# A change to a kernel

A Trainium2 kernel in raw Bass for eight cores. Each change is traced through the code before it is run; then its result is given, and at the end why.

## The inputs

From the reference program:

~~~python
kernel_name = 'mk_sandwich_d1_jaxref_1024_f1374e'
def setup_inputs(seed: int = 0):
    np.random.seed(seed)
    _w = jnp.asarray
    def _L0_attn_setup():
        import math
        import jax, jax.numpy as jnp
        import numpy as np
        D_MODEL = 1024
        N_HEADS = 16
        D_K = D_MODEL // N_HEADS
        EPS = 1e-06
        def _kernel_feats(data, P):
            norm = 1.0 / math.sqrt(math.sqrt(D_K))
            proj = jnp.einsum('bhnd,fd->bhnf', data * norm, P)
            return jax.nn.relu(proj) + 1e-06
        key = jax.random.key(seed)
        ks = jax.random.split(key, 10)
        B, N = (4, 8192)
        s = 1.0 / math.sqrt(D_MODEL)
        inp = {'x': jax.random.normal(ks[0], (B, N, D_MODEL), jnp.float32), 'Wq': jax.random.normal(ks[1], (D_MODEL, D_MODEL), jnp.float32) * s, 'bq': jnp.zeros((D_MODEL,), jnp.float32), 'Wk': jax.random.normal(ks[2], (D_MODEL, D_MODEL), jnp.float32) * s, 'bk': jnp.zeros((D_MODEL,), jnp.float32), 'Wv': jax.random.normal(ks[3], (D_MODEL, D_MODEL), jnp.float32) * s, 'bv': jnp.zeros((D_MODEL,), jnp.float32), 'Wo': jax.random.normal(ks[4], (D_MODEL, D_MODEL), jnp.float32) * s, 'bo': jnp.zeros((D_MODEL,), jnp.float32), 'P': jax.random.normal(ks[5], (D_K, D_K), jnp.float32)}
        return inp
    _L0_attn_in = _L0_attn_setup()
    def _L0_ffn_setup():
        import jax, jax.numpy as jnp
        import numpy as np
        MANT_BITS = 8
        _PWL_X = jnp.linspace(-4.0, 4.0, 33, dtype=jnp.float32)
        _PWL_Y = 0.5 * _PWL_X * (1.0 + jax.lax.erf(_PWL_X / jnp.sqrt(jnp.float32(2.0))))
        def float2fix(x, mantissa_bits):
            s = jnp.float32(2.0 ** mantissa_bits)
            q = jnp.round(x * s) / s
            return x + jax.lax.stop_gradient(q - x)
        def pwlin_gelu_basic(x, mantissa_bits_in, mantissa_bits_out):
            xq = float2fix(x, mantissa_bits_in)
            y = jnp.interp(xq, _PWL_X, _PWL_Y)
            y = jnp.where(xq > 4.0, xq, jnp.where(xq < -4.0, jnp.float32(0.0), y))
            return float2fix(y, mantissa_bits_out)
        key = jax.random.key(seed)
        k_x, k_w1, k_b1, k_w2, k_b2 = jax.random.split(key, 5)
        dim, ff_dim = (1024, 4096)
        B, S = (32, 512)
        sc1 = 1.0 / np.sqrt(dim)
        sc2 = 1.0 / np.sqrt(ff_dim)
        return {'x': jax.random.normal(k_x, (B, S, dim), dtype=jnp.float32), 'w1': jax.random.uniform(k_w1, (dim, ff_dim), jnp.float32, -sc1, sc1), 'b1': jax.random.uniform(k_b1, (ff_dim,), jnp.float32, -sc1, sc1), 'w2': jax.random.uniform(k_w2, (ff_dim, dim), jnp.float32, -sc2, sc2), 'b2': jax.random.uniform(k_b2, (dim,), jnp.float32, -sc2, sc2)}
    _L0_ffn_in = _L0_ffn_setup()
    _d = {
        "L0_attn_x": _L0_attn_in["x"],
        "L0_attn_Wq": _L0_attn_in["Wq"],
        "L0_attn_bq": _L0_attn_in["bq"],
        "L0_attn_Wk": _L0_attn_in["Wk"],
        "L0_attn_bk": _L0_attn_in["bk"],
        "L0_attn_Wv": _L0_attn_in["Wv"],
        "L0_attn_bv": _L0_attn_in["bv"],
        "L0_attn_Wo": _L0_attn_in["Wo"],
        "L0_attn_bo": _L0_attn_in["bo"],
        "L0_attn_P": _L0_attn_in["P"],
        "L0_ffn_w1": _L0_ffn_in["w1"],
        "L0_ffn_b1": _L0_ffn_in["b1"],
        "L0_ffn_w2": _L0_ffn_in["w2"],
        "L0_ffn_b2": _L0_ffn_in["b2"],
    }
    _x0 = _d["L0_attn_x"]
    _d["L0_attn_x"] = jax.random.normal(jax.random.fold_in(jax.random.key(seed), 1), (32, 2048, 1024), dtype=_x0.dtype)
    del _x0
    return _d
~~~

## The kernel

This version passes the check below. Parts that the changes do not touch are left out, as marked.

~~~python
import contextlib
import numpy as np
import ml_dtypes
import concourse.bass as bass
import concourse.mybir as mybir
from concourse.bass_utils import run_bass_kernel_spmd
F32 = mybir.dt.float32
BF16 = mybir.dt.bfloat16
I32 = mybir.dt.int32
AF = mybir.ActivationFunctionType
ALU = mybir.AluOpType
BFNP = ml_dtypes.bfloat16
AX = mybir.AxisListType.X
B, N, D, H, DK, FF = 32, 2048, 1024, 16, 64, 4096
NCORES = 8
BCORE = B // NCORES
NT = BCORE * N // 128
NBLK = NT // 2
NQ = 8
# ... lines 20 to 26 stand in the diff
MAGIC = 49152.0
def build_program():
    nc = bass.Bass("TRN2", target_bir_lowering=False)
    def inp(name, shape, dt=F32):
        return nc.dram_tensor(name, shape, dt, kind="ExternalInput").ap()
    xin = inp("xin", [BCORE, N, D])
    wq_n = inp("wq_n", [D, D])
    wk_n = inp("wk_n", [D, D])
    wv_t = inp("wv_t", [D, D])
# ... lines 36 to 47 left out
    yout = nc.dram_tensor("yout", [BCORE, N, D], F32, kind="ExternalOutput").ap()
    qscr = nc.dram_tensor("qscr", [NBLK, 256, D], BF16).ap()
    mscr = nc.dram_tensor("mscr", [BCORE, 128, 8 * D], BF16).ap()
# ... lines 51 to 55 left out
    with es:
        sems = {}
        def sem(name):
            if name not in sems:
                sems[name] = es.enter_context(nc.semaphore("s_" + name))
            return sems[name]
        base = 16512
        KB = 1024
        def sb(name, kb, cols, dt):
            off = base + int(kb * KB)
            return nc.alloc_sbuf_tensor_at(name, [128, cols], dt, offset=off, align_bytes=32)[:]
# ... lines 67 to 76 left out
        wv = sb("wv", 80, 8 * D, BF16)
        stk = sb("stk", 96, 8 * D, BF16)
        wqp = sb("wqp", 96, 8 * D, BF16)
        wo = sb("wo", 112, 8 * D, BF16)
        xr = [sb(f"xr{i}", k, D, F32) for i, k in enumerate((128, 132, 136, 140, 156, 160))]
        xn = [sb(f"xn{i}", 144 + 2 * i, D, BF16) for i in range(2)]
        xnT = [sb(f"xnT{i}", k, D, BF16).rearrange("p (c j) -> p c j", j=128)
               for i, k in enumerate((158, 152, 154, *range(0, 28, 2), 172.25, 148, 150, 156))]
# ... lines 85 to 93 stand in the diff
        kvs = sb("kvs", 190.25, 8 * 129, F32).rearrange("p (c j) -> p c j", j=129)
        kvb = sb("kvb", 194.5, D, BF16).rearrange("p (c j) -> p c j", j=128)
        kvT = sb("kvT", 196.5, D, BF16)
        ksbc = sb("ksbc", 198.5, D, BF16)
        mst = [sb(f"mst{i}", 200.5 + 2 * i, D, BF16) for i in range(2)]
        mskb = sb("mskb", 205, 128, BF16)
        pbb = sb("pbb", 205.25, 128, BF16)
        pbf = sb("pbf", 205.5, 128, F32)
# ... lines 102 to 105 left out
        qc = sb("qc", 207.375, 16, F32)
        den = [sb(f"den{i}", 207.4375 + i / 16, 16, F32) for i in range(2)]
        rden = [sb(f"rden{i}", 207.5625 + i / 16, 16, F32) for i in range(2)]
        msb = sb("msb", 64, 8 * D, BF16)
        w2r = [sb(f"w2r{i}", k, 2 * D, BF16) for i, k in enumerate((80, 84, 88, 92, 190.25, 104))]
        rr = [sb(f"rr{i}", 96 + 4 * i, D, F32) for i in range(2)]
        y0b = [sb(f"y0b{i}", 112 + 4 * i, D, F32) for i in range(2)]
        y1b = sb("y1b", 120, D, F32)
        kbuf = [sb(f"kbuf{i}", k, D, I32) for i, k in enumerate((124, 200.5))]
        jbi = sb("jbi", 148, D, I32)
        jbf = jbi.bitcast(F32)
        segb = sb("segb", 168.25, D, I32)
        qf = [sb(f"qf{i}", k, 8 * 256, BF16).rearrange("p (c j) -> p c j", j=256)
# ... lines 119 to 124 stand in the diff
        bot = sb("bot", 152, D, F32)
        b2t = sb("b2t", 194.5, D, F32)
        idb = sb("idb", 204.5, 128, BF16)
        one = sb("one", 204.75, 128, BF16)
        mv = sb("mv", 206, 2 * NT, F32)
        rsA = sb("rsA", 206.5, NT, F32)
        st = sb("st", 206.75, 96, F32)
        b1s = sb("b1s", 207.125, 32, F32)
# ... lines 133 to 136 left out
        bk = [es.enter_context(nc.psum_tensor(f"bk{i}", [128, 512], F32)) for i in range(8)]
        bk = [b[:] for b in bk]
        psT = bk[4].bitcast(BF16)
        FB = [bk[2], bk[3]]
        HB = [bk[6], bk[7]]
        ACC = [bk[0], bk[1], bk[4], bk[5]]
# ... lines 143 to 148 left out
        def m_stored(s, c):
            return 16 * (4 * s + c // 2 + 1)
        def m_evicted(s, c, hf):
            if s == BCORE - 1:
                return sem("me_s"), 24 + 2 * c + hf + 1
            return sem("me_v" if hf else "me_s"), 8 * s + c + 1
        def q_banks(r):
            if r < TAIL or r % 2:
# ... lines 157 to 169 stand in the diff
        @block.tensor
        def _(pe):
            def transpose_x(t):
                pe.wait_ge(sem("xn"), t + 1)
                if t:
                    pe.wait_ge(sem("te"), t)
                for c in range(8):
                    i = pe.transpose(psT[:, c * 128:c * 128 + 128],
                                     in_=xn[t % 2][:, c * 128:c * 128 + 128], identity=idb)
                i.then_inc(sem("tp"), 1)
            def fold_k(n):
# ... lines 181 to 189 left out
                for c in range(4):
                    o = (hf * 4 + c) * D + d * 128
                    i = pe.matmul(bk[n % 4][:, c * 128:c * 128 + 128], lhsT=stk[:, o:o + 128], rhs=pbb,
                                  start=(c == 0), stop=(c == 3))
                i.then_inc(sem("foldmm"), 1)
            def fold_q(n):
# ... lines 196 to 201 left out
                for c in range(4):
                    o = (hf * 4 + c) * D + d * 128
                    i = pe.matmul(bk[4][:, c * 128:c * 128 + 128], lhsT=stq[:, o:o + 128], rhs=pbb,
                                  start=(c == 0), stop=(c == 3))
                i.then_inc(sem("foldqmm"), 1)
            def k_proj(t):
                for hf in range(2):
# ... lines 209 to 216 left out
                    if t >= 18:
                        pe.wait_ge(sem("qe"), 2 * (t - 18) + hf + 1)
                    elif t:
                        pe.wait_ge(sem("ka"), 2 * (t - 1) + hf + 1)
                    for d in range(8):
                        i = pe.matmul(bk[hf], lhsT=xnT[t % 21][:, d, :],
# ... lines 223 to 225 left out
            def v_proj(t):
                for hf in range(2):
# ... lines 228 to 232 left out
                    elif t == 0:
                        pass
                    elif s >= 0 and u == 1:
                        pe.wait_ge(sem("kso"), 2 * s + hf + 1)
                    elif s >= 0 and 5 <= u < 13:
# ... lines 238 to 240 left out
                    for d in range(8):
                        i = pe.matmul(bk[2 + hf], lhsT=xnT[t % 21][:, d, :],
# ... lines 243 to 245 left out
            def q_proj(r):
                if r == 0:
                    pe.wait_ge(sem("foldQ"), 16)
                for hf in range(2):
                    pe.wait_ge(sem("qseed"), 2 * r + hf + 1)
                    for d in range(8):
                        i = pe.matmul(bk[q_banks(r)[hf]], lhsT=xnT[r % 21][:, d, :],
                                      rhs=wqp[:, d * D + hf * 512:d * D + hf * 512 + 512],
                                      start=False, stop=(d == 7), skip_group_check=True)
                    i.then_inc(sem("qmm"), 1)
            def kv_acc(t):
# ... lines 257 to 264 left out
                for c in range(8):
                    b = bk[5 + c // 3]
# ... lines 267 to 270 left out
                i.then_inc(sem("kvmm"), 1)
            def ksum_bc(s, t):
                if s < BCORE - 1:
                    pe.wait_ge(sem("ve"), 2 * t + 2)
                pe.wait_ge(sem("dg"), s + 1)
                for hf in range(2):
                    pe.matmul(bk[(2 if s < BCORE - 1 else 4) + hf], lhsT=one,
                              rhs=kvb[:, 4 * hf:4 * hf + 4, :], start=True, stop=True).then_inc(sem("ksmm"), 1)
            def kv_transpose(s):
                pe.wait_ge(sem("mk"), s + 1)
                if s == BCORE - 1:
                    pe.wait_ge(sem("kso"), 2 * BCORE)
                if s:
                    pe.wait_ge(sem("kvT"), s)
                else:
                    pe.wait_ge(sem("te"), 8)
                for c in range(8):
                    i = pe.transpose(psT[:, c * 128:c * 128 + 128], in_=kvb[:, c, :], identity=idb)
                i.then_inc(sem("kvtmm"), 1)
            def m_mm(s, c, t):
                for hf in range(2):
                    if c == 0 and hf == 0:
                        pe.wait_ge(sem("kvT"), s + 1)
                        if s == 0:
                            pe.wait_ge(sem("cw"), 24)
                    if s < BCORE - 1:
                        pe.wait_ge(sem("ve"), 2 * t + hf + 1)
                    elif c:
                        pe.wait_ge(*m_evicted(s, c - 1, hf))
                    i = pe.matmul(bk[(2 if s < BCORE - 1 else 4) + hf], lhsT=kvT[:, c * 128:c * 128 + 128],
                                  rhs=wo[:, c * D + hf * 512:c * D + hf * 512 + 512], start=True, stop=True)
                    i.then_inc(sem("mmm"), 1)
# ... lines 303 to 315 left out
            def w1_mm(g, a):
# ... lines 317 to 323 left out
                if g == 0:
                    pe.wait_ge(sem("qe"), 2 * (NT - 4) + a + 1)
# ... lines 326 to 353 left out
            for x, b0, rdy, done in ((bkx, 5, "bkx", "bkmm"), (bqx, 0, "bqx", "bqmm")):
                pe.wait_ge(sem(rdy), 1)
                for c in range(8):
                    i = pe.matmul(bk[b0 + c // 4][:, (c % 4) * 128:(c % 4) * 128 + 128],
# ... lines 358 to 367 left out
            for t in range(1, NT + 17):
# ... lines 369 to 386 left out
                if (u == 1 and 0 <= s < BCORE - 1) or t == NT:
# ... lines 388 to 415 left out
        def _(v):
            def cast_w(k, dst, src, landed):
                a = slice(2 * k * D, (2 * k + 1) * D)
# ... lines 419 to 426 left out
            def apply(t):
                if 2 <= t < 10:
                    v.wait_ge(sem("tp"), t - 1)
                elif t >= 10:
                    v.wait_ge(sem(f"t{t % 2}"), 16 * ((t - 10) // 2 + 1))
                v.wait_ge(sem("mv"), t + 1)
                v.tensor_scalar(out=xn[t % 2], in0=xr[t % 4], scalar1=mv[:, 2 * t:2 * t + 1],
                                scalar2=rsA[:, t:t + 1], op0=ALU.subtract, op1=ALU.mult)._wait_ge(
                    sem("rs"), t + 1).then_inc(sem("xn"), 1)
            def evac(t):
                v.tensor_copy(out=xnT[t], in_=chunks(psT, 8))._wait_ge(
                    sem("tp"), t + 1).then_inc(sem("te"), 1)
            def fold_out(n, dst):
                hf, d = divmod(n % 16, 8)
                v.tensor_copy(out=dst[:, d * D + hf * 512:d * D + hf * 512 + 512], in_=bk[n % 4])._wait_ge(
                    sem("foldmm"), n + 1).then_inc(sem("foldV"), 1)
            def k_add(t, hf):
                if t >= 2 and hf == 0:
                    v.wait_ge(sem("kvmm"), t - 1)
                if t == 0:
                    v.wait_ge(sem("bkb"), hf + 1)
                v.tensor_tensor(out=kf[t % 2][:, hf * 512:hf * 512 + 512], in0=bk[hf],
                                in1=bkb[:, hf * 512:hf * 512 + 512], op=ALU.add)._wait_ge(
                    sem("kmm"), 2 * t + hf + 1).then_inc(sem("ka"), 1)
            def k_floor(t):
                v.tensor_scalar(out=kf[t % 2], in0=kf[t % 2], scalar1=EPS_ATT, scalar2=None,
                                op0=ALU.max)._wait_ge(sem("ka"), 2 * t + 2).then_inc(sem("kf"), 1)
            def ksum_diag(s):
                if s:
                    v.wait_ge(sem("kvtmm"), s)
                v.tensor_tensor(out=kvb, in0=idb.unsqueeze(1).to_broadcast([128, 8, 128]),
                                in1=kvs[:, :, 128:129].to_broadcast([128, 8, 128]), op=ALU.mult)._wait_ge(
                    sem("kve"), 3 * s + 3).then_inc(sem("dg"), 1)
            def ksum_out(s):
                if s:
# ... lines 462 to 468 stand in the diff
                    v.wait_ge(sem("dadd"), 16 * s)
                v.reduce_sum(out=qc, in_=ksbc.rearrange("p (h j) -> p h j", h=16), axis=AX)._wait_ge(
# ... lines 471 to 495 stand in the diff
                    v.wait_ge(sem("qc"), 2 * (r // 16) + 2)
                v.tensor_tensor(out=d, in0=d, in1=qc, op=ALU.add)._wait_ge(
                    sem("dsum"), r + 1).then_inc(sem("dadd"), 1)
                v.reciprocal(out=i, in_=d)._wait_ge(sem("dadd"), r + 1).then_inc(sem("drec"), 1)
# ... lines 500 to 509 stand in the diff
                    v.wait_ge(sem("c4"), 16)
                v.wait_ge(sem("ksmm"), 2 * s + 2)
                for c in range(8):
                    i = v.scalar_tensor_tensor(out=kvb[:, c, :], in0=bvb[:, c * 128:c * 128 + 128],
                                               scalar=kvs[:, c, 128:129], in1=kvs[:, c, 0:128],
                                               op0=ALU.mult, op1=ALU.add)
                i.then_inc(sem("kvb"), 1)
                v.tensor_tensor(out=kvb, in0=kvb, in1=mskb.unsqueeze(1).to_broadcast([128, 8, 128]),
                                op=ALU.mult)._wait_ge(sem("kvb"), s + 1).then_inc(sem("mk"), 1)
            def kv_t_out(s):
                if s:
                    v.wait_ge(sem("mmm"), 16 * s)
                v.tensor_copy(out=kvT, in_=psT)._wait_ge(sem("kvtmm"), s + 1).then_inc(sem("kvT"), 1)
            def m_out(s, c):
# ... lines 524 to 526 left out
                v.tensor_copy(out=mst[c % 2][:, 512:1024], in_=bk[3])._wait_ge(
                    sem("mmm"), 2 * n + 2).then_inc(sem("me_v"), 1)
            def centre_wo(c):
# ... lines 530 to 532 left out
                v.reduce_sum(out=m, in_=a, axis=AX).then_inc(sem("cw"), 1)
                v.tensor_scalar(out=m, in0=m, scalar1=-1.0 / D, scalar2=None, op0=ALU.mult)._wait_ge(
                    sem("cw"), 3 * c + 1).then_inc(sem("cw"), 1)
                v.tensor_scalar(out=wo[:, c * D:c * D + D], in0=a, scalar1=m, scalar2=None,
                                op0=ALU.add)._wait_ge(sem("cw"), 3 * c + 2).then_inc(sem("cw"), 1)
            def centre_bo():
                m = col(90)
                v.reduce_sum(out=m, in_=bot, axis=AX)._wait_ge(sem("bo"), 16).then_inc(sem("cb"), 1)
                v.tensor_scalar(out=m, in0=m, scalar1=-1.0 / D, scalar2=None, op0=ALU.mult)._wait_ge(
                    sem("cb"), 1).then_inc(sem("cb"), 1)
                v.tensor_scalar(out=bot, in0=bot, scalar1=m, scalar2=None, op0=ALU.add)._wait_ge(
                    sem("cb"), 2).then_inc(sem("cb"), 1)
            def x2_add(J, s2):
                m = 2 * J + s2
                v.wait_ge(sem(f"x{m % 6}"), x_landed(m))
                for hf in range(2):
                    a = xr[m % 6][:, hf * 512:hf * 512 + 512]
                    v.scalar_tensor_tensor(out=a, in0=FB[hf], scalar=col(50 + 5 * s2), in1=a,
                                           op0=ALU.mult, op1=ALU.add)._wait_ge(
                        sem("or"), 3 * m + 3).then_inc(sem("xres"), 1)
            def x2_norm(J, s2):
                m = 2 * J + s2
                v.wait_ge(sem(f"t{1 - s2}" if m else "t0"), 464 + 16 * ((m - 1) // 2))
                v.tensor_scalar(out=xn2, in0=xr[m % 6], scalar1=mv[:, 2 * m:2 * m + 1],
                                scalar2=col(60 + 5 * s2), op0=ALU.subtract, op1=ALU.mult)._wait_ge(
# ... lines 558 to 566 left out
            def gelu_p(g):
                v.wait_ge(sem("j"), g + 1)
                v.tensor_tensor(out=jbf, in0=jbi, in1=y1b, op=ALU.mult)._wait_ge(
                    sem("d"), g + 1).then_inc(sem("p"), 1)
            def gelu_z(g):
                v.scalar_tensor_tensor(out=jbf, in0=jbf, scalar=1.0 / 64.0, in1=y0b[g % 2], op0=ALU.mult,
                                       op1=ALU.add)._wait_ge(sem("p"), g + 1).then_inc(sem("z"), 1)
            def gelu_y(g):
                if g >= 3:
                    v.wait_ge(sem("w2mm"), w2_read(g - 3))
                v.tensor_scalar(out=yb[g % 3], in0=jbf, scalar1=MAGIC, scalar2=MAGIC, op0=ALU.add,
                                op1=ALU.subtract)._wait_ge(sem("z"), g + 1).then_inc(sem("y"), 1)
            def drain(j, n):
# ... lines 580 to 584 left out
                v.scalar_tensor_tensor(out=rr[s2][:, hf * 512:hf * 512 + 512], in0=ACC[n], scalar=MAGIC,
                                       in1=c_mag.to_broadcast([128, 512]), op0=ALU.add, op1=ALU.subtract,
                                       accum_out=col(28 + 9 * s2 + hf)).then_inc(sem("dr"), 1)
            def y_add(j, s2):
                m = 2 * j + s2
                v.tensor_tensor(out=rr[s2], in0=rr[s2], in1=xr[m % 6], op=ALU.add)._wait_ge(
                    sem("nrm"), m + 1).then_inc(sem("add"), 1)
            def y_norm_last():
                m = NT - 2
                v.tensor_scalar(out=rr[0], in0=rr[0], scalar1=col(35), scalar2=col(36), op0=ALU.mult,
                                op1=ALU.add)._wait_ge(sem("fr"), 7 * m + 7).then_inc(sem("nrm"), 1)
            def y_add_last(hf):
                a = slice(hf * 512, hf * 512 + 512)
                v.tensor_tensor(out=rr[1][:, a], in0=rr[1][:, a], in1=xr[(NT - 1) % 6][:, a],
                                op=ALU.add)._wait_ge(sem("nrm"), NT + hf).then_inc(sem("add"), 1)
# ... lines 600 to 605 left out
            v.tensor_scalar(out=pbf, in0=pbf, scalar1=CNORM, scalar2=None,
                            op0=ALU.mult).then_inc(sem("pbf"), 1)
            v.tensor_copy(out=bkx.rearrange("p (c j) -> p c j", c=8),
                          in_=bkn.unsqueeze(2).to_broadcast([128, 8, 128])).then_inc(sem("bkx"), 1)
            v.tensor_copy(out=bqx.rearrange("p (c j) -> p c j", c=8),
                          in_=bqn.unsqueeze(2).to_broadcast([128, 8, 128])).then_inc(sem("bqx"), 1)
            v.tensor_copy(out=pbb, in_=pbf)._wait_ge(sem("pbf"), 1).then_inc(sem("pbb"), 1)
            for hf in range(2):
                v.tensor_scalar(out=bkb[:, hf * 512:hf * 512 + 512], in0=bk[5 + hf], scalar1=EPS_ATT,
                                scalar2=None, op0=ALU.add)._wait_ge(sem("bkmm"), 1).then_inc(sem("bkb"), 1)
# ... lines 616 to 634 left out
            k_add(1, 1)
            cast_w(2, wv, wvf, "lv2")
            cast_w(3, wv, wvf, "lv3")
            k_floor(0)
            k_floor(1)
            stats(2)
            stats(3)
            apply(2)
# ... lines 643 to 649 stand in the diff
                    ksum_out(s)
# ... lines 651 to 656 stand in the diff
                    x2_norm(0, 0)
                if t == NT + 10:
# ... lines 659 to 671 stand in the diff
                if 1 < t < NT:
                    k_add(t, 1)
                    k_floor(t)
                if u == 1 and 0 <= s < BCORE - 1:
                    ksum_diag(s)
                if 0 <= s < BCORE - 1 and u == 3:
                    kv_mask(s)
                if 0 <= s < BCORE - 1 and u == 4:
                    kv_t_out(s)
                if t == 3:
                    v.wait_ge(sem("c1"), 32)
                    v.tensor_scalar(out=b1s, in0=b1s, scalar1=256.0, scalar2=None,
                                    op0=ALU.mult).then_inc(sem("b1s"), 1)
# ... lines 685 to 690 left out
                if 0 <= s < BCORE - 1 and 5 <= u < 13:
# ... lines 692 to 696 left out
            for g in range(NG + LAG):
# ... lines 698 to 705 left out
                    gelu_p(g - 1)
                if front and i == 5:
                    x2_norm(J, 0)
                    x2_add(J, 1)
                if front and i == 6:
                    x2_norm(J, 1)
                if j and i in (5, 6):
                    y_add(j - 1, i - 5)
# ... lines 714 to 724 stand in the diff
            y_norm_last()
            y_add(NBLK - 1, 0)
            for hf in range(2):
                y_add_last(hf)
        @block.scalar
        def _(a):
            def cast_w(k, dst, src, landed):
                b = slice((2 * k + 1) * D, (2 * k + 2) * D)
                a.copy(out=dst[:, b], in_=src[:, b])._wait_ge(sem(landed), 16).then_inc(sem("castS"), 1)
            def fold_k_out(n):
                hf, d = divmod(n, 8)
                a.copy(out=wkp[:, d * D + hf * 512:d * D + hf * 512 + 512], in_=bk[n % 4])._wait_ge(
                    sem("foldmm"), n + 1).then_inc(sem("foldS"), 1)
            def fold_q_out(n):
                hf, d = divmod(n, 8)
                a.copy(out=wqp[:, d * D + hf * 512:d * D + hf * 512 + 512], in_=bk[4])._wait_ge(
                    sem("foldqmm"), n + 1).then_inc(sem("foldQ"), 1)
            def v_out(t):
                for hf in range(2):
                    if t >= 2 and hf == 0:
                        a.wait_ge(sem("kvmm"), t - 1)
                    a.copy(out=vt[t % 2][:, hf * 4:hf * 4 + 4, 0:128], in_=chunks(bk[2 + hf]))._wait_ge(
                        sem("vmm"), 2 * t + hf + 1).then_inc(sem("ve"), 1)
            def q_seed(r):
                t = r + 17
                for hf in range(2):
                    if t < NT:
                        a.wait_ge(sem("ka"), 2 * t + hf + 1)
                    elif r == TAIL - 1:
                        a.wait_ge(sem("qe"), 2 * (r - 1) + hf + 1)
                    elif r == TAIL:
                        a.wait_ge(sem("kve"), 3 * BCORE)
                    elif r == NT - 2:
                        a.wait_ge(sem("me_s"), 40)
                    else:
                        a.wait_ge(sem("qe"), 2 * (r - 2) + hf + 1)
                    a.copy(out=bk[q_banks(r)[hf]],
                           in_=bqb[:, hf * 512:hf * 512 + 512]).then_inc(sem("qseed"), 1)
            def q_out(r):
# ... lines 764 to 778 stand in the diff
            def kv_out(s):
                if s:
                    a.wait_ge(sem("mk"), s)
                for i, n in enumerate((3, 3, 2)):
# ... lines 783 to 799 stand in the diff
                if n >= 2:
                    a.wait_ge(sem(f"m{c % 2}"), 16 * (n // 2))
                for hf in range(2 if last else 1):
                    a.copy(out=mst[c % 2][:, hf * 512:hf * 512 + 512], in_=bk[(4 if last else 2) + hf])._wait_ge(
                        sem("mmm"), 2 * n + hf + 1).then_inc(sem("me_s"), 1)
            def o_seed(J, s2):
                for hf in range(2):
                    if J == 0 and s2 == 0:
                        a.wait_ge(sem("ve"), 2 * NT)
                        a.wait_ge(sem("cb"), 3)
                    elif s2 == 0:
# ... lines 811 to 813 left out
                    a.copy(out=FB[hf], in_=bot[:, hf * 512:hf * 512 + 512]).then_inc(sem("oseed"), 1)
            def acc_seed(j, n):
                hf = n % 2
                if j == 0:
                    if n == 0:
                        a.wait_ge(sem("b2"), 16)
                        a.wait_ge(sem("me_s"), 40)
                        a.wait_ge(sem("qe"), 2 * NT)
                else:
                    a.wait_ge(sem("dr"), 4 * (j - 1) + n + 1)
                a.copy(out=ACC[n], in_=b2t[:, hf * 512:hf * 512 + 512]).then_inc(sem("aseed"), 1)
            def o_square(J, s2):
# ... lines 826 to 830 left out
                elif J == 1:
                    a.wait_ge(sem("sq2"), 2)
                elif J:
# ... lines 834 to 852 left out
            def y_square(j, s2):
# ... lines 854 to 856 left out
                elif s2 and j < NBLK - 2:
# ... lines 858 to 895 left out
            def gelu_seg(g):
                if g == 0:
                    a.wait_ge(sem("qn"), TAIL)
# ... lines 899 to 912 left out
            for hf in range(2):
                a.copy(out=bqb[:, hf * 512:hf * 512 + 512], in_=bk[hf])._wait_ge(
# ... lines 915 to 925 left out
            for t in range(1, NT + 15):
# ... lines 927 to 931 left out
                    q_seed(t - 17)
                if 7 <= t < 15:
                    fold_q_out(2 * (t - 7))
                if t < NT:
                    v_out(t)
                if 7 <= t < 15:
                    fold_q_out(2 * (t - 7) + 1)
                if t == NT:
# ... lines 940 to 949 stand in the diff
                    o_square(0, 1)
                if t == NT + 10:
                    x2_square(0, 1)
                if t >= 17:
                    q_out(t - 17)
                if t - 17 in (48, 52, 56, 58):
                    load_w1((48, 52, 56, 58).index(t - 17))
                if 0 <= s < BCORE - 1 and u == 0:
# ... lines 958 to 1007 left out
        def _(p):
            def rstd(t):
                ve = col(24 + t % 4)
                p.tensor_scalar(out=ve, in0=mv[:, 2 * t + 1:2 * t + 2], scalar1=1.0, scalar2=EPS_LN,
                                op0=ALU.mult, op1=ALU.add)._wait_ge(sem("mv"), t + 1).then_inc(sem("ve1"), 1)
                p.tensor_tensor(out=rsA[:, t:t + 1], in0=ve, in1=c_half, op=ALU.pow)._wait_ge(
                    sem("ve1"), t + 1).then_inc(sem("rs"), 1)
            def o_rstd(J, s2):
# ... lines 1016 to 1019 left out
                p.tensor_tensor(out=col(o + 2), in0=col(o), in1=col(o + 1), op=ALU.add)._wait_ge(
                    sem("sq"), m + 1).then_inc(sem("or"), 1)
                p.tensor_scalar(out=col(o + 3), in0=col(o + 2), scalar1=1.0 / D, scalar2=EPS_LN, op0=ALU.mult,
                                op1=ALU.add)._wait_ge(sem("or"), 3 * m + 1).then_inc(sem("or"), 1)
                p.tensor_tensor(out=col(o + 4), in0=col(o + 3), in1=c_half, op=ALU.pow)._wait_ge(
                    sem("or"), 3 * m + 2).then_inc(sem("or"), 1)
            def x2_rstd(J, s2):
# ... lines 1027 to 1031 left out
                p.tensor_tensor(out=col(o + 1), in0=mean, in1=mean, op=ALU.mult).then_inc(sem("r2"), 1)
                p.tensor_scalar(out=col(o + 2), in0=col(o), scalar1=1.0 / D, scalar2=EPS_LN, op0=ALU.mult,
                                op1=ALU.add)._wait_ge(sem("sq2"), m + 1).then_inc(sem("r2"), 1)
# ... lines 1035 to 1038 left out
            def y_rstd(j, s2):
# ... lines 1040 to 1043 left out
                p.tensor_tensor(out=col(o + 3), in0=col(o), in1=col(o + 1), op=ALU.add)._wait_ge(
                    sem("dr"), 2 * m + 2).then_inc(sem("fr"), 1)
                p.tensor_scalar(out=col(o + 4), in0=col(o + 3), scalar1=-1.0 / D, scalar2=0.0, op0=ALU.mult,
                                op1=ALU.add)._wait_ge(sem("fr"), 7 * m + 1).then_inc(sem("fr"), 1)
                p.tensor_tensor(out=col(o + 5), in0=col(o + 4), in1=col(o + 4), op=ALU.mult)._wait_ge(
                    sem("fr"), 7 * m + 2).then_inc(sem("fr"), 1)
                p.tensor_scalar(out=col(o + 6), in0=col(o + 2), scalar1=1.0 / D, scalar2=EPS_LN, op0=ALU.mult,
                                op1=ALU.add)._wait_ge(sem("sq3"), m + 1).then_inc(sem("fr"), 1)
                p.tensor_tensor(out=col(o + 6), in0=col(o + 6), in1=col(o + 5), op=ALU.subtract)._wait_ge(
                    sem("fr"), 7 * m + 4).then_inc(sem("fr"), 1)
                p.tensor_tensor(out=col(o + 7), in0=col(o + 6), in1=c_half, op=ALU.pow)._wait_ge(
# ... lines 1055 to 1068 stand in the diff
                r = (i + 4) % 8 * 128
                p.dma_start(out=dst[:, k * D:k * D + D],
                            in_=w1_d[r:r + 128, k * D:k * D + D]).then_inc(sem("gw1" if i < 4 else "gw1s"), 16)
            def cast_w2(n):
                p.dma_start(out=w2scr[:, n * D:n * D + D],
                            in_=w2_d[n * 128:n * 128 + 128, :]).then_inc(sem("gw2"), 16)
            p.wait_ge(sem("vinit"), 5)
            for t in range(5):
                rstd(t)
# ... lines 1078 to 1081 left out
                            in_=rows(wq_n)[:, 2 * k:2 * k + 2, :]).then_inc(sem("gwq"), 16)
            for t in range(1, NT):
                if t + 4 < NT:
                    rstd(t + 4)
                if t == 16:
                    p.wait_ge(sem("foldqmm"), 16)
                    p.wait_ge(sem("cw"), 24)
                if 12 <= t < 60 and t % 3 < 2:
                    cast_w2((t - 12) // 3 * 2 + t % 3)
# ... lines 1091 to 1098 stand in the diff
                    x2_rstd(0, 0)
                if t == NT + 9:
                    o_rstd(0, 1)
                if t == NT + 10:
                    x2_rstd(0, 1)
            for g in range(NG):
                j, i = divmod(g, NQ)
                J = j + 1
# ... lines 1107 to 1118 left out
        def _(y):
            def load_w(name, k, dst, src):
                y.dma_start(out=chunks(dst, 8)[:, 2 * k:2 * k + 2, :],
                            in_=rows(src)[:, 2 * k:2 * k + 2, :]).then_inc(sem(f"{name}{k}"), 16)
            def load_x(t):
                if t >= 4:
                    y.wait_ge(sem("xn"), t - 3)
                y.dma_start(out=xr[t % 4], in_=xtile[t]).then_inc(sem(f"x{t % 4}"), 16)
            def transpose_x(t):
                if t >= 21:
                    y.wait_ge(sem("qmm"), 2 * (t - 21) + 2)
# ... lines 1130 to 1138 stand in the diff
                y.dma_start(out=mscr[s, :, c * D:c * D + D], in_=mst[c % 2]).then_inc(sem(f"m{c % 2}"), 16)
            def load_q(J):
                if J >= 2:
# ... lines 1142 to 1147 stand in the diff
            def load_x2(m):
                if m >= 6:
# ... lines 1150 to 1156 stand in the diff
                else:
                    y.wait_ge(sem("xn"), NT)
                y.dma_start(out=xr[m % 6], in_=xtile[m]).then_inc(sem(f"x{m % 6}"), 16)
            def load_m(s, k):
                a = slice(2 * k * D, 2 * k * D + 2 * D)
                if s:
                    y.wait_ge(sem("omm"), 4 * (8 * s - 1) + 4)
                else:
                    y.wait_ge(sem("kmm"), 2 * NT)
                for c in (2 * k, 2 * k + 1):
                    y.wait_ge(sem(f"m{c % 2}"), m_stored(s, c))
                y.dma_start(out=msb[:, a], in_=mscr[s][:, a]).then_inc(sem(f"msb{k}"), 16)
            def load_w2(n):
                o = (n % 16) * 2 * D
                if n == 0:
# ... lines 1172 to 1178 stand in the diff
                    y.wait_ge(sem("w2mm"), w2_read((n - 6) // 2))
                y.dma_start(out=w2r[n % 6], in_=w2scr[:, o:o + 2 * D]).then_inc(sem(f"w{n % 6}"), 16)
            def y_store(j, s2):
                m = 2 * j + s2
                y.wait_ge(sem("add"), m + 1)
                y.dma_start(out=ytile[m], in_=rr[s2]).then_inc(sem(f"o{s2}"), 16)
            for out, src in ((pbf, pbd_d), (idb, idb_d), (bqn, bq_d), (bkn, bk_d)):
                y.dma_start(out=out, in_=src).then_inc(sem("c0"), 16)
# ... lines 1187 to 1200 left out
            for t in range(1, NT + 18):
# ... lines 1202 to 1207 left out
                if t in (3, 4, 6, 8):
                    k = (3, 4, 6, 8).index(t)
# ... lines 1210 to 1217 left out
                if t == NT - 2:
                    y.wait_ge(sem("qmm"), 90)
                    y.dma_start(out=bot, in_=bo_d.to_broadcast([128, D])).then_inc(sem("bo"), 16)
# ... lines 1221 to 1242 left out
                if t == NT + 13:
                    y.wait_ge(sem("mmm"), 64)
                    y.dma_start(out=b2t, in_=b2_d.to_broadcast([128, D])).then_inc(sem("b2"), 16)
# ... lines 1246 to 1249 left out
            for g in range(NG + LAG):
# ... lines 1251 to 1255 left out
                    load_x2(2 * J + 2)
                    load_x2(2 * J + 3)
                if front and i in (5, 6):
                    s2 = i - 5
                    if J >= 2:
                        y.wait_ge(sem("w1mm"), 16 * (J - 1))
                    y.wait_ge(sem("xa"), 2 * J + s2 + 1)
                    y.dma_start_transpose(out=xnF[J % 2][:, :, s2 * 128:s2 * 128 + 128],
# ... lines 1264 to 1269 stand in the diff
                    load_m(J // 8, 3)
                if g >= LAG:
                    for n in (2 * q + 6, 2 * q + 7):
                        if n < 16 * NBLK:
                            load_w2(n)
                if front and i == 5 and J + 1 < NBLK:
                    load_q(J + 1)
            y_store(NBLK - 1, 0)
            for hf in range(2):
                b = slice(hf * 512, hf * 512 + 512)
                y.wait_ge(sem("add"), NT + hf)
# ... lines 1281 to 1284 left out
def _host_inputs(inputs):
# ... lines 1286 to 1311 left out
    return [dict(common, xin=x[i * BCORE:(i + 1) * BCORE]) for i in range(NCORES)]
def kernel(**inputs):
# ... lines 1314 to 1316 left out
    return np.concatenate([np.asarray(r["yout"]) for r in res.results], axis=0)
~~~

## The check

Each version is built for the chip and then run in the instruction-level simulator with its race detector on. The run must end, and the outputs must be finite and agree with the reference within bounds. A version can fail by a data race, a semaphore race, a deadlock, NaN or inf, wrong values, a read of memory that it has not written, or a refusal by the build. The simulator fills memory that was never written with NaN and refuses most reads of bytes that still belong to an earlier tile.

## Change 1, to the kernel above

~~~diff
--- before.py
+++ after.py
@@ -20,7 +20,7 @@
 LAG = 3
 NG = NBLK * NQ
 TAIL = NT - 16
-ON_POOL = range(TAIL, NT - 7, 2)
+LATE = 4
 CNORM = float(DK ** -0.25)
 EPS_LN = 1e-5
 EPS_ATT = 1e-6
@@ -85,9 +85,9 @@
         kf = [sb(f"kf{i}", 160 + 2 * i, D, BF16) for i in range(2)]
         vt = [sb(f"vt{i}", 164 + 2080 * i / KB, 8 * 130, BF16).rearrange("p (c j) -> p c j", j=130)
               for i in range(2)]
-        qr = [sb(f"qr{i}", k, D, BF16) for i, k in enumerate((168.25, 170.25, 136, 138))]
-        prod = [sb(f"prod{i}", k, D, F32) for i, k in enumerate((28, 160, 190.25))]
-        qn = [sb(f"qn{i}", k, D, BF16) for i, k in enumerate((174.25, 176.25, 140, 142))]
+        qr = [sb(f"qr{i}", k, D, BF16) for i, k in enumerate((168.25, 170.25, 136, 138, 140, 142))]
+        prod = sb("prod", 28, D, F32)
+        qn = [sb(f"qn{i}", 174.25 + 2 * i, D, BF16) for i in range(2)]
         bkb = sb("bkb", 178.25, D, F32)
         bvb = sb("bvb", 182.25, D, F32)
         bqb = sb("bqb", 186.25, D, F32)
@@ -119,6 +119,8 @@
               for i, k in enumerate((164, 174.25))]
         xnF = [sb(f"xnF{i}", k, 8 * 256, BF16).rearrange("p (c j) -> p c j", j=256)
                for i, k in enumerate((178.25, 186.25))]
+        qx = sb("qx", 108, D, BF16)
+        px = sb("px", 110, 512, F32)
         xn2 = sb("xn2", 144, D, BF16)
         junk = sb("junk", 146, D, BF16)
         yb = [sb(f"yb{i}", k, D, BF16) for i, k in enumerate((172.25, 182.25, 184.25))]
@@ -157,13 +159,7 @@
                 return (0, 1)
             return (6, 7) if r < NT - 2 else (4, 5)
         def q_feat(r):
-            return qr[r % 2 + (2 if r >= TAIL else 0)]
-        def q_scaled(r):
-            return qn[r % 2 + (2 if r >= TAIL else 0)]
-        def q_prod(r):
-            if r >= TAIL and r % 2 == 0:
-                return prod[1]
-            return prod[2 if r >= NT - 7 else 0]
+            return qr[r % 2 if r < TAIL else 2 + r % 4]
         def x_turned(t):
             return sem(f"t{t % 2}"), 16 * ((t - 8) // 2 + 1)
         block = es.enter_context(nc.Block())
@@ -462,7 +458,8 @@
                     v.wait_ge(sem("prod"), 16 * s)
                     v.wait_ge(sem("dsum"), 16 * s)
                 for hf in range(2):
-                    v.tensor_copy(out=ksbc[:, hf * 512:hf * 512 + 512], in_=bk[2 + hf])._wait_ge(
+                    v.tensor_copy(out=ksbc[:, hf * 512:hf * 512 + 512],
+                                  in_=bk[(2 if s < BCORE - 1 else 4) + hf])._wait_ge(
                         sem("ksmm"), 2 * s + hf + 1).then_inc(sem("kso"), 1)
             def ksum_eps(s):
                 if s:
@@ -471,25 +468,17 @@
                     sem("kso"), 2 * s + 2).then_inc(sem("qc"), 1)
                 v.tensor_scalar(out=qc, in0=qc, scalar1=EPS_ATT, scalar2=EPS_ATT, op0=ALU.mult,
                                 op1=ALU.add)._wait_ge(sem("qc"), 2 * s + 1).then_inc(sem("qc"), 1)
-            def q_product(r):
+            def q_den(r):
                 if r:
-                    v.wait_ge(sem("dsum"), r - 1 if r >= TAIL else r)
+                    v.wait_ge(sem("dsum"), r)
                 if r % 16 == 0:
                     v.wait_ge(sem("kso"), 2 * (r // 16) + 2)
-                if r == NT - 7:
-                    v.wait_ge(sem("mk"), BCORE)
-                v.tensor_tensor(out=q_prod(r), in0=q_feat(r), in1=ksbc, op=ALU.mult)._wait_ge(
+                v.tensor_tensor(out=prod, in0=q_feat(r), in1=ksbc, op=ALU.mult)._wait_ge(
                     sem("qe"), 2 * r + 2).then_inc(sem("prod"), 1)
-            def q_den(r):
-                if r in ON_POOL:
-                    ready = sem("prodG"), ON_POOL.index(r) + 1
-                else:
-                    q_product(r)
-                    ready = sem("prod"), r + 1 - sum(k < r for k in ON_POOL)
                 if r >= 2:
                     v.wait_ge(sem("drec"), r - 1)
-                v.reduce_sum(out=den[r % 2], in_=q_prod(r).rearrange("p (h j) -> p h j", h=16), axis=AX)._wait_ge(
-                    *ready).then_inc(sem("dsum"), 1)
+                v.reduce_sum(out=den[r % 2], in_=prod.rearrange("p (h j) -> p h j", h=16),
+                             axis=AX)._wait_ge(sem("prod"), r + 1).then_inc(sem("dsum"), 1)
             def q_norm(r):
                 d, i = den[r % 2], rden[r % 2]
                 if r % 16 == 0:
@@ -500,10 +489,32 @@
                 if r >= 2:
                     v.wait_ge(sem(f"q{r % 2}"), 16 * (r // 2))
                 heads = "p (h j) -> p h j"
-                v.scalar_tensor_tensor(out=q_scaled(r).rearrange(heads, h=16),
+                v.scalar_tensor_tensor(out=qn[r % 2].rearrange(heads, h=16),
                                        in0=q_feat(r).rearrange(heads, h=16), scalar=EPS_ATT,
                                        in1=i.unsqueeze(2).to_broadcast([128, 16, 64]), op0=ALU.add,
                                        op1=ALU.mult)._wait_ge(sem("drec"), r + 1).then_inc(sem("qn"), 1)
+            def late_den(k, hf):
+                a = slice(hf * 512, hf * 512 + 512)
+                if hf == 0:
+                    v.wait_ge(sem("ql"), 16 * k + 16)
+                    v.wait_ge(sem("kso"), 2 * BCORE)
+                    v.wait_ge(sem("qn" if k == 0 else "qz"), TAIL if k == 0 else k)
+                else:
+                    v.wait_ge(sem("ld"), 6 * k + 2)
+                v.tensor_tensor(out=px, in0=qx[:, a], in1=ksbc[:, a], op=ALU.mult).then_inc(sem("ld"), 1)
+                v.reduce_sum(out=den[0][:, 8 * hf:8 * hf + 8], in_=px.rearrange("p (h j) -> p h j", h=8),
+                             axis=AX)._wait_ge(sem("ld"), 6 * k + 2 * hf + 1).then_inc(sem("ld"), 1)
+            def late_norm(k):
+                d, i = den[0], rden[0]
+                if k == 0:
+                    v.wait_ge(sem("qc"), 2 * BCORE)
+                v.tensor_tensor(out=d, in0=d, in1=qc, op=ALU.add)._wait_ge(
+                    sem("ld"), 6 * k + 4).then_inc(sem("ld"), 1)
+                v.reciprocal(out=i, in_=d)._wait_ge(sem("ld"), 6 * k + 5).then_inc(sem("ld"), 1)
+                heads = qx.rearrange("p (h j) -> p h j", h=16)
+                v.scalar_tensor_tensor(out=heads, in0=heads, scalar=EPS_ATT,
+                                       in1=i.unsqueeze(2).to_broadcast([128, 16, 64]), op0=ALU.add,
+                                       op1=ALU.mult)._wait_ge(sem("ld"), 6 * k + 6).then_inc(sem("qz"), 1)
             def kv_mask(s):
                 if s == 0:
                     v.wait_ge(sem("c1"), 32)
@@ -643,7 +654,7 @@
             apply(3)
             evac(2)
             stats(4)
-            for t in range(1, NT + 16):
+            for t in range(1, NT + 12):
                 s, u = divmod(t, 16)
                 s -= 1
                 if u == 2 and 0 <= s < BCORE - 1:
@@ -651,6 +662,8 @@
                     ksum_eps(s)
                 if t == NT + 2:
                     kv_mask(s)
+                if t == NT + 4:
+                    kv_t_out(s)
                 if t == NT + 7:
                     x2_add(0, 0)
                 if t == NT + 8:
@@ -659,13 +672,15 @@
                     x2_add(0, 1)
                 if t == NT + 11:
                     x2_norm(0, 1)
-                if t >= 18:
+                if 18 <= t < TAIL + 18:
                     q_den(t - 18)
                 if t == NT:
                     ksum_diag(s)
+                if t == NT + 1:
+                    ksum_out(s)
                 if 1 < t < NT:
                     k_add(t, 0)
-                if t >= 18:
+                if 18 <= t < TAIL + 18:
                     q_norm(t - 18)
                 if t == NT + 1:
                     ksum_eps(s)
@@ -714,11 +729,12 @@
                 if 1 <= g <= NG:
                     gelu_z(g - 1)
                     gelu_y(g - 1)
-                if 1 <= g <= 2:
-                    q_den(NT - 3 + g)
-                    q_norm(NT - 3 + g)
                 if g < NG:
                     gelu_j(g)
+                if LATE <= j < LATE + 16 and i < 2:
+                    late_den(j - LATE, i)
+                if LATE <= j < LATE + 16 and i == 3:
+                    late_norm(j - LATE)
                 if g >= LAG and q % NQ == NQ - 1:
                     for n in range(4):
                         drain(q // NQ, n)
@@ -764,15 +780,17 @@
                 for hf in range(2):
                     if r == TAIL:
                         a.wait_ge(sem("xn"), NT)
-                    if r >= 2 and hf == 0:
+                    if 2 <= r < TAIL and hf == 0:
                         a.wait_ge(sem("qn"), r - 1)
+                    elif r >= TAIL + 4 and hf == 0:
+                        a.wait_ge(sem(f"q{r % 2}"), 16 * ((r - 4) // 2 + 1))
                     a.activation(out=q_feat(r)[:, hf * 512:hf * 512 + 512], in_=bk[q_banks(r)[hf]],
                                  func=AF.Relu)._wait_ge(sem("qmm"), 2 * r + hf + 1).then_inc(sem("qe"), 1)
             def load_w1(i):
                 if i == 0:
                     a.wait_ge(sem("gw1s"), 256)
                 if i == 3:
-                    a.wait_ge(sem("dsum"), NT - 8)
+                    a.wait_ge(sem("dsum"), TAIL)
                 a.wait_ge(sem("qmm"), 2 * min(48 + 4 * i, 58) + 2)
                 a.dma_start(out=w1[:, i * FF:i * FF + FF],
                             in_=w1scr[:, i * FF:i * FF + FF]).then_inc(sem("w1l"), 16)
@@ -783,17 +801,6 @@
                     a.copy(out=kvs[:, 3 * i:3 * i + n, :],
                            in_=bk[5 + i][:, 0:129 * n].rearrange("p (c j) -> p c j", j=129))._wait_ge(
                         sem("kvmm"), 16 * s + 16).then_inc(sem("kve"), 1)
-            def ksum_out_last():
-                s = BCORE - 1
-                a.wait_ge(sem("prod"), 16 * s)
-                a.wait_ge(sem("qc"), 2 * s)
-                for hf in range(2):
-                    a.copy(out=ksbc[:, hf * 512:hf * 512 + 512], in_=bk[4 + hf])._wait_ge(
-                        sem("ksmm"), 2 * s + hf + 1).then_inc(sem("kso"), 1)
-            def kv_t_out_last():
-                s = BCORE - 1
-                a.wait_ge(sem("mmm"), 16 * s)
-                a.copy(out=kvT, in_=psT)._wait_ge(sem("kvtmm"), s + 1).then_inc(sem("kvT"), 1)
             def m_out(s, c):
                 n = 8 * s + c
                 last = s == BCORE - 1
@@ -940,10 +947,6 @@
                     kv_out(s)
                 if t >= NT:
                     q_seed(t - 16)
-                if t == NT + 1:
-                    ksum_out_last()
-                if t == NT + 4:
-                    kv_t_out_last()
                 if t == NT + 6:
                     o_square(0, 0)
                 if t == NT + 9:
@@ -1055,14 +1058,6 @@
                     sem("fr"), 7 * m + 5).then_inc(sem("fr"), 1)
                 p.tensor_tensor(out=col(o + 8), in0=col(o + 4), in1=col(o + 7), op=ALU.mult)._wait_ge(
                     sem("fr"), 7 * m + 6).then_inc(sem("fr"), 1)
-            def q_product(r):
-                if r == TAIL:
-                    p.wait_ge(sem("kvmm"), NT)
-                    p.wait_ge(sem("kso"), 2 * BCORE)
-                else:
-                    p.wait_ge(sem("dsum"), r - 1)
-                p.tensor_tensor(out=q_prod(r), in0=q_feat(r), in1=ksbc, op=ALU.mult)._wait_ge(
-                    sem("qe"), 2 * r + 2).then_inc(sem("prodG"), 1)
             def cast_w1(n):
                 i, k = divmod(n, 4)
                 dst = w1[:, 4 * FF + i * FF:] if i < 4 else w1scr[:, (i - 4) * FF:]
@@ -1091,8 +1086,6 @@
                 if 16 <= t < 63 and (t - 16) % 3 < 2:
                     cast_w1((t - 16) // 3 * 2 + (t - 16) % 3)
             for t in range(NT, NT + 11):
-                if t - 18 in ON_POOL:
-                    q_product(t - 18)
                 if t == NT + 6:
                     o_rstd(0, 0)
                 if t == NT + 7:
@@ -1130,9 +1123,25 @@
                 y.wait_ge(sem("xn"), t + 1)
                 y.dma_start_transpose(out=xnT[t % 21], in_=xn[t % 2]).then_inc(x_turned(t)[0], 16)
             def q_store(r):
-                y.wait_ge(sem("qn"), r + 1)
+                if r < TAIL:
+                    y.wait_ge(sem("qn"), r + 1)
+                else:
+                    y.wait_ge(sem("qe"), 2 * r + 2)
                 y.dma_start(out=qscr[r // 2, r % 2 * 128:r % 2 * 128 + 128, :],
-                            in_=q_scaled(r)).then_inc(sem(f"q{r % 2}"), 16)
+                            in_=qn[r % 2] if r < TAIL else q_feat(r)).then_inc(sem(f"q{r % 2}"), 16)
+            def late_load(k):
+                r = TAIL + k
+                if k:
+                    y.wait_ge(sem("qs"), 16 * k)
+                else:
+                    y.wait_ge(sem("qmm"), 2 * NT)
+                    y.wait_ge(sem("q0"), 512)
+                    y.wait_ge(sem("q1"), 512)
+                y.dma_start(out=qx, in_=qscr[r // 2, r % 2 * 128:r % 2 * 128 + 128, :]).then_inc(sem("ql"), 16)
+            def late_store(k):
+                r = TAIL + k
+                y.wait_ge(sem("qz"), k + 1)
+                y.dma_start(out=qscr[r // 2, r % 2 * 128:r % 2 * 128 + 128, :], in_=qx).then_inc(sem("qs"), 16)
             def m_store(s, c):
                 for hf in range(2):
                     y.wait_ge(*m_evicted(s, c, hf))
@@ -1142,6 +1151,8 @@
                     y.wait_ge(sem("omm"), 4 * (J - 2) + 4)
                 elif J == 0:
                     y.wait_ge(sem("kvmm"), NT)
+                if J >= TAIL // 2:
+                    y.wait_ge(sem("qs"), 256)
                 for k in range(2):
                     y.wait_ge(sem(f"q{k}"), 16 * (TAIL // 2) if J == 1 else 16 * (J + 1))
                 y.dma_start_transpose(out=qf[J % 2], in_=qscr[J]).then_inc(sem(f"f{J % 2}"), 16)
@@ -1150,7 +1161,7 @@
                     y.wait_ge(sem("add"), m - 5)
                 elif m >= 4:
                     y.wait_ge(sem("qmm"), 128)
-                    y.wait_ge(sem("dsum"), NT)
+                    y.wait_ge(sem("kvmm"), NT)
                 elif m >= 2:
                     y.wait_ge(sem("q0"), 512)
                     y.wait_ge(sem("q1"), 512)
@@ -1172,7 +1183,7 @@
                     y.wait_ge(sem("gw2"), 512)
                     y.wait_ge(sem("vmm"), 2 * NT)
                 elif n == 4:
-                    y.wait_ge(sem("dsum"), NT)
+                    y.wait_ge(sem("mk"), BCORE)
                 elif n == 5:
                     y.wait_ge(sem("qmm"), 2 * NT)
                 if n >= 6:
@@ -1264,6 +1275,10 @@
                                           in_=xn2).then_inc(sem(f"t{s2}"), 16)
                 if j and i in (5, 6):
                     y_store(j - 1, i - 5)
+                if LATE <= j < LATE + 16 and i == 4:
+                    late_store(j - LATE)
+                if LATE <= j + 1 < LATE + 16 and i == 7:
+                    late_load(j + 1 - LATE)
                 if i >= 5 and (J + 1) % 8 == 0 and J + 1 < NBLK:
                     load_m((J + 1) // 8, i - 5)
                 if i == 0 and J % 8 == 0 and J < NBLK:
~~~

### Trace

1. The diff in order. Constants: `ON_POOL` goes, `LATE = 4` comes (NT=64, TAIL=48, NBLK=32, NG=256).
   - Buffers: `qr` gets slots at 140 and 142; `prod` shrinks to one at 28; `qn` to two at 174.25 and 176.25; `qx` (108) and `px` (110) are new.
   - `q_feat`: `qr[2 + r % 4]` for r ≥ 48.
   - Vector: `ksum_out` also takes banks 4 and 5; `q_product` folds into `q_den`; `late_den` and `late_norm` (sems `ql`, `ld`, `qz`) are new; loop bounds move; `kv_t_out(3)` and `ksum_out(3)` arrive from Scalar.
   - Scalar: `q_out` waits on `q0`/`q1` for r ≥ 52; `load_w1(3)` waits `dsum` 48; `ksum_out_last` and `kv_t_out_last` go.
   - Pool: its product goes.
   - Sync: tail `q_store` sends `q_feat(r)` after `qe`; `late_load` and `late_store` (`qs`) are new; waits change in `load_q`, `load_x2`, `load_w2`.

2. Do `qx` and `px` collide? `qx` is 108–110 and `px` 110–112 KiB. `wqp` (96–112) is last read by `q_proj`; `late_load(0)` waits `qmm` 128. `rr` ends at 104, and `w2r[5]` is 104–108. `px` is first written after `ql` 16, hence after that load. No overlap among printed live buffers.

3. The `ld` count. For k, the products and sums give 6k+1, 6k+2, 6k+3, 6k+4; the sums wait 6k+1 and 6k+3; the add waits 6k+4 and gives 6k+5; the reciprocal waits that and gives 6k+6; the last operation waits 6k+6 and gives `qz` k+1. For k=15: 91 to 96, then `qz` 16. The next `px` and `den[0]` writes wait `qz` k, and k=0 waits `qn` 48. The chain is complete.

4. Does `qx` get overwritten early? `late_load(k)` waits `qs` 16k, `late_store(k)` waits `qz` k+1, `late_den` waits `ql` 16k+16. One load and one store are in flight at most, so each partial count is unambiguous. `load_q(J>=24)` waits `qs` 256, all sixteen stores, so the DRAM rows are rewritten first. Store 15 is scheduled at j=19, i=4, and block 24's load comes later (about j=22), so no cycle.

5. `ksum_out(3)` on Vector at t=65: `prod` 48 and `dsum` 48 are met by `q_den(47)`, issued just above at t=65. `prod` now counts every r, so `r + 1` agrees. `ksum_eps(3)` waits `dadd` 48, given by `q_norm(47)`, placed before it. `kv_transpose(3)` waits `kso` 8 before reusing bank 4. `kv_t_out(3)` at t=68 follows `kv_mask(3)` at t=66. `ksbc` (198.5–200.5) lies between `b2t` and `kbuf[1]`, and `qc` has no printed alias, so both can serve the late phase.

6. Removed buffers. `load_w1(3)` covers 24–32 KiB, where `prod` sits; `dsum` 48 is the last reading sum. `load_x2(4..5)` covers 156–164, where `kf` is read until `kvmm` 64. `w2r[4]` overlaps `kvs`, last read before `mk` 4. `qf[1]` overlaps `qn` at 174.25–178.25, guarded by `q0`/`q1` 384. That guard and the new Scalar wait need the store counts to mean what they say.

7. How many stores share `q0`? For r < 48, `q_norm(r)` has `v.wait_ge(sem(f"q{r % 2}"), 16 * (r // 2))`, so store r is issued only after store r−2 has landed. Previously this ran through r=63. Now `q_norm` stops at r=47, and tail stores have only `y.wait_ge(sem("qe"), 2 * r + 2)`.

8. First trips of the tail on even r. `q_out(48)` writes `qr[2]` and waits `xn` 64. `q_out(50)` writes `qr[4]`: the `elif r >= TAIL + 4` is false and the first branch is false, so no `q0` wait. Store 46 is issued after `qn` 47, store 48 after `qe` 98, store 50 after `qe` 102. Is store 48 held until 46 lands? Scalar's `q_seed(48)` waits `kve`, `q_seed(50)` waits `qe`; `q_proj` waits `qseed`. None of those printed waits depends on `q0` reaching 384 or 400.

9. Does the queue order them? All stores issue from Sync, but the Trainium skill's DMA page states that completion is not FIFO per issuing engine, and that two DMAs in flight on one semaphore let a wait be passed by the later one's early increments. Stores 46, 48 and 50 can therefore all be raising `q0` together.

10. Which wait is exposed? `q_out(52)` waits `16 * ((52 - 4) // 2 + 1)` = 400, meaning stores 0 to 48 have landed. With 368 settled (store 44, waited by `q_norm(46)`), 32 more are needed, while 48 can come from stores 46, 48 and 50. Some of 50's increments can replace some of 48's. Store 50 is issued on `qe` 102, before `q_out(52)` can be ordered with anything from 48. After a false pass, `q_out(52)` overwrites `qr[2]` while store 48 may still read it. The odd side repeats with r=53, `q1` 400 and stores 47, 49, 51.

11. Could r=56 repair it? It waits `q0` 432, for stores through 52; store 54 needs only `qe` 110, and `q_out(54)` waits 416, again reachable by a mixture. The pattern recurs at the last even trip, r=62 with 480. The waits for 512 in `late_load(0)` and `load_x2(2)` are totals and remain sound. `load_q(1)`'s 384 may be similarly mixed; the call site is left out.

12. Could an unseen line close it? Sync lines 1202–1207 and 1221–1242 are left out, as are Scalar's 958–1007. The printed chain from store 48 to store 50 has no completion wait, and elsewhere the printed rings (`x`, `t`, `m`) keep one transfer in flight per semaphore.

13. Weighing: space, the late chain, banks and deadlock close. The fault met first is `q_out`'s partial-count wait on `q0`/`q1`, which increments of different stores can meet; the overwrite of `qr[2]` would be its consequence. A semaphore race is forecast, with a pass possible if stores of one queue are taken as ordered by the checker.

Verdict before the run: it fails with a semaphore race (chance of passing: 30 in 100).

### Result

The version failed with a semaphore race.

~~~text
SemaphoreRace: Activation (I-24796) waits for semaphore $193 s_q0 >= 400, which can be met by SP (I-30930) (incremented it to 368), SP (I-30958) (incremented it to 384), SP (I-30962) (incremented it to 400) and also by SP (I-30930) (incremented it to 368), SP (I-30962) (incremented it to 400), SP (I-30970) (incremented it to 416): on hardware the wait may pass after either.
~~~

## Trying a fix

Steps 7 to 10 found it. Scalar's `s_q0 >= 400` is `q_out(52)`. The message's first set ends with stores 44, 46 and 48 (368, 384, 400); its second omits 46 and takes 50 (416). Each tail store needs its same-parity predecessor landed before issue, the order `q_norm` supplied.

~~~diff
--- before.py
+++ after.py
@@ -1128,4 +1128,5 @@
                 else:
                     y.wait_ge(sem("qe"), 2 * r + 2)
+                    y.wait_ge(sem(f"q{r % 2}"), 16 * (r // 2))
                 y.dma_start(out=qscr[r // 2, r % 2 * 128:r % 2 * 128 + 128, :],
                             in_=qn[r % 2] if r < TAIL else q_feat(r)).then_inc(sem(f"q{r % 2}"), 16)
~~~

Store 48 now waits for 384 and store 50 for 400, so 50's increments follow those that `q_out(52)` counts. The odd side closes likewise. Sync waits only for stores it issued earlier, so the added waits form no cycle by themselves, and no bytes or counts change. The remaining risk is a second fault behind this one, in the late phase or a left-out line. Chance of passing: 82 in 100.

The patched version passed the check.

The run confirms the added wait: the check passes (not run on a chip). It cures the fault: one store per parity is in flight, and `load_q(1)`'s 384 is exact too. It gives up the overlap of tail store r with store r−2, though the two read different buffers, and Sync waits in line. "needs its same-parity predecessor landed before issue" is too strong: a counter per `qr` slot, each used by one store at a time, would also identify the landed store.

## Why change 1 failed

A wait for at least a count identifies its transfers only if every other increment is ordered after the wait, or after the increments that it counted. Before the change, `q_norm`'s `v.wait_ge(sem(f"q{r % 2}"), 16 * (r // 2))` gave that order for every store.

A chip could be harmed: the Trainium skill's DMA page says that transfers sharing a semaphore can satisfy a wait before the earlier one has fully landed.

The trace in hindsight. The forecast was right. Steps 7 to 10 decided it: the lost `q_norm` wait, then the exposed 400.

Step 10's "With 368 settled (store 44, waited by `q_norm(46)`), 32 more are needed" holds: that line waits `16 * (46 // 2)` = 368, which is stores 0 to 44, 23 of them, and 400 is 25 stores.

The result settles step 13's doubt about queue order: for this wait the checker does not take the increments of one queue's stores as ordered. Step 12 rested in part on left-out lines; the failing run shows that they did not close the wait.

To carry over. When a change drops the wait that kept one DMA in flight per semaphore, recheck every partial-count wait on that semaphore. A total over all its transfers stays sound; a partial count is made sound by restoring the order, or by one semaphore per reused slot.
